# A change to a kernel

A Trainium2 kernel in raw Bass. Each change is traced through the code before it is run; then its result is given, and at the end why.

## The inputs

From the reference program:

~~~python
kernel_name = 'mk_gnn_preln_d2_gnn_r8_f19c20'
~~~

The reference program's inputs, by name, type and shape:

~~~text
x: float32 [6250, 128]
src: int32 [206250]
dst: int32 [206250]
edge_attr_64: float32 [206250, 64]
L0_gnn_W1: float32 [128, 128]
L0_gnn_b1: float32 [128]
L0_gnn_W2: float32 [128, 128]
L0_gnn_b2: float32 [128]
L1_gnn_u: float32 [64, 64]
L1_gnn_w1: float32 [256, 256]
L1_gnn_b1: float32 [256]
L1_gnn_w2: float32 [256, 256]
L1_gnn_b2: float32 [256]
L1_gnn_w3: float32 [256, 128]
L1_gnn_b3: float32 [128]
~~~

## The kernel

This version passes the check below. Parts that the changes do not touch are left out, as marked.

~~~python
import itertools
from contextlib import ExitStack
import concourse.bass as bass
from concourse import mybir
ALU = mybir.AluOpType
ACT = mybir.ActivationFunctionType
AX = mybir.AxisListType
F32 = mybir.dt.float32
F16 = mybir.dt.float16
I32 = mybir.dt.int32
I16 = mybir.dt.int16
P = 128
N, F = 6250, 128
E = 206250
HI = -(-N // P)
NP = HI * P
# ... lines 17 to 29 left out
NB = NG // BG
BN = BG * GN
# ... lines 32 to 51 left out
EF = 64
HOT = AQ * AC * AW + EF - AW
# ... lines 54 to 67 left out
AROUNDS = -(-NP // AW)
assert OVER % AC == 0 and 0 < OVER < AE and TURNS * AQ * AU == AT and AU % AS == 0
def build(nc, x, src, dst, attr, W1, b1, W2, b2, u, w1, c1, w2, c2, w3, c3, out):
    with ExitStack() as top:
        def sb(name, shape, dt, ctx=top):
            return ctx.enter_context(nc.sbuf_tensor(name, shape, dt))
        def ps(name, shape, ctx):
            return ctx.enter_context(nc.psum_tensor(name, shape, F32))
        def sem(name, ctx=top):
            return ctx.enter_context(nc.semaphore(name))
        def scratch(name, shape, dt):
            return nc.dram_tensor(name, shape, dt, kind="Internal").ap()
# ... lines 80 to 86 stand in the diff
        pstart = sb("pstart", [TP, FETCHES], F32)
        pcode = sb("pcode", [TP, FETCHES], F32)
# ... lines 89 to 95 left out
        W1_sb = sb("W1_sb", [P, F], F32)
        agg = sb("agg", [2 * EF, NP + AW], F32)
# ... lines 98 to 123 left out
        def inverse_root(ch, y, root, d, t):
            ch.link(nc.vector.reciprocal(y, root))
            ch.link(nc.vector.tensor_tensor(t, y, y, ALU.mult))
            ch.link(nc.vector.tensor_tensor(t, t, d, ALU.mult))
# ... lines 128 to 149 left out
        TB = 4
        BATCH = [(k, min(TB, HI - k)) for k in range(0, HI, TB)]
# ... lines 152 to 163 left out
        g_all = sb("g_all", [P, HI, 2, F], F16)
        g_hi, g_lo = g_all[:, :, 0, :], g_all[:, :, 1, :]
        operand_ctx = top.enter_context(ExitStack())
        scaled = sb("scaled", [P, 2, GB, F], F32, operand_ctx)
        gap = sb("gap", [P, 6 * F], F32, operand_ctx)
        h = sb("h", [P, HI, F], F32, operand_ctx)
        with ExitStack() as ph:
# ... lines 171 to 192 left out
            most_i = sb("most_i", [1, 1], I32, ph)
            rnd = sb("rnd", [1, 1], F32, ph)
# ... lines 195 to 202 stand in the diff
            hi_n = sb("hi_n", [TP, FETCHES, PN], I32, ph)
            turn_n = sb("turn_n", [TP, FETCHES, PN], F32, ph)
# ... lines 205 to 207 left out
            arows = sb("arows", [P, AU, AQ, AC, EF], F32, ph)
# ... lines 209 to 215 left out
            tp = ps("tp1", [P, 2, 512], ph)
            agg_p = ps("agg_p", [P, AS, 512], ph)
            heads_p = agg_p[:, :, :].rearrange("p b n -> p (b n)")
# ... lines 219 to 230 stand in the diff
            s_const = sem("s_const", ph)
            s_codes = sem("s_codes", ph)
# ... lines 233 to 257 left out
            s_shift = sem("s_shift", ph)
            s_w = sem("s_w1", ph)
# ... lines 260 to 271 left out
            s_norm_p = sem("s_norm_p", ph)
            s_norm = sem("s_norm", ph)
# ... lines 274 to 288 left out
            def _(sp):
# ... lines 290 to 338 left out
                sp.wait_ge(s_w, 32)
            @block.gpsimd
            def _(pool):
# ... lines 342 to 381 left out
                nc.gpsimd.tensor_scalar(sdis[:, :], dis[:, :], SC1, 0.0, ALU.mult, ALU.add).then_inc(s_sdis, 1)
# ... lines 383 to 401 left out
            def _(dve):
# ... lines 403 to 411 left out
                def add_unit(r, i, k):
# ... lines 413 to 416 left out
                    for q in range(AQ):
                        dve.wait_ge(s_moved, n * AQ + (q + AS * AQ))
                        nc.vector.tensor_tensor(agg[:, bass.ds(at[q], AW)], agg[:, bass.ds(at[q], AW)],
                                                agg_p[:, k % AS, q * EF:q * EF + AW], ALU.add).then_inc(s_moved, 1)
# ... lines 421 to 425 left out
                nc.vector.tensor_scalar(ident[:, :], rel[:, :], 0.0, None, ALU.is_equal).then_inc(s_iota, 1)
# ... lines 427 to 435 left out
                nc.vector.tensor_scalar(tgt[:, :], tgt[:, :], -0.5, None, ALU.add).then_inc(s_heads_b, 1)
# ... lines 437 to 451 left out
                for n in range(UNITS_A):
# ... lines 453 to 463 left out
                    elif m == 7:
# ... lines 465 to 468 left out
                        nc.vector.tensor_scalar(var[:, :], mean_var[:, :, 1], EPS, None, ALU.add).then_inc(s_var, 1)
                    elif m == 19:
                        dve.wait_ge(s_root, 1)
                        inverse_root(ch, rstd[:, :], root[:, :], var[:, :], tmp[:, :])
                        nc.vector.scalar_tensor_tensor(out=shift[:, :], in0=mean_var[:, :, 0], scalar=-1.0,
                                                       in1=rstd[:, :], op0=ALU.mult, op1=ALU.mult).then_inc(s_shift, 1)
# ... lines 475 to 482 left out
                    elif m == 8:
                        dve.wait_ge(s_w, 32)
                        nc.vector.tensor_tensor(square[:, :], W1_sb[:, :], W1_sb[:, :], ALU.mult).then_inc(s_square, 1)
# ... lines 486 to 501 left out
                    elif m == 20:
                        dve.wait_ge(s_recounted, HI)
                        ch.link(nc.vector.tensor_scalar(cnt2[:, :], sign2[:, :], 0.5, SR / 2.0, ALU.mult, ALU.add))
                        nc.vector.scalar_tensor_tensor(out=cnt[:, 0:HI], in0=cnt[:, 0:HI], scalar=float(SR),
                                                       in1=cnt2[:, :], op0=ALU.mult, op1=ALU.add).then_inc(s_first, 1)
                    elif m == 22:
# ... lines 508 to 511 left out
                        nc.vector.tensor_scalar(deg[:, :], deg[:, :], 1.0, 1.0, ALU.add, ALU.max).then_inc(s_var, 1)
# ... lines 513 to 537 left out
                    elif m == 21:
                        dve.wait_ge(s_norm, 1)
# ... lines 540 to 552 left out
                with dve.If(rounds > 1):
                    with dve.Fori(1, rounds) as r:
                        nc.vector.tensor_scalar(iota_w[:, :], iota_w[:, :], float(AW), None, ALU.add).then_inc(s_turn, 1)
                        nc.vector.tensor_scalar(base_i[:, :], base_i[:, :], AW, NP, ALU.add, ALU.min).then_inc(s_turn, 1)
# ... lines 557 to 566 left out
            def _(act):
# ... lines 568 to 593 left out
                act.dma_start(W1_sb[:, :], W1).then_inc(s_w, 16)
                with nc.allow_non_contiguous_dma(reason="a bias, one element per partition"):
                    act.dma_start(b1_sb[:, :], b1.rearrange("(p a) -> p a", a=1)).then_inc(s_w, 16)
                for f, (t, c, n) in enumerate(AFILL):
                    act.wait_ge(s_aturned, f + 1)
                    nc.scalar.copy(relT[:, t:AT:2, c:c + n].rearrange("p q c -> p c q"),
# ... lines 600 to 609 left out
                nc.scalar.activation(root[:, :], var[:, :], ACT.Sqrt).then_inc(s_root, 1)
                act.wait_ge(s_norm_p, 1)
                nc.scalar.activation(norm[:, :], norm_p[:, :], ACT.Sqrt).then_inc(s_norm, 1)
                act.wait_ge(s_shift, 1)
                for i, (k, n) in enumerate(BATCH):
                    for c in range(k, k + n):
# ... lines 616 to 626 stand in the diff
                    if i == 2:
                        act.wait_ge(s_pads, 2)
# ... lines 629 to 636 left out
                def scale(q):
# ... lines 638 to 640 left out
                    for c in range(n):
                        ins = nc.scalar.activation(scaled[:, q % 2, c, :], h[:, k + c, :], ACT.Identity,
                                                   scale=sdis[:, k + c:k + c + 1])
                    ins.then_inc(s_scaled, 1)
                    act.wait_ge(s_scaled, q + 1)
                    nc.scalar.copy(g_hi[:, k:k + n, :], scaled[:, q % 2, 0:n, :]).then_inc(s_hi, 1)
                act.wait_ge(s_stored, 48)
                act.wait_ge(s_sdis, 1)
# ... lines 649 to 655 stand in the diff
                def sum_unit(r, i, k):
                    n = (r * TURNS + i) * AU + k
# ... lines 658 to 660 left out
                    for q in range(AQ):
                        for c in range(AC):
                            e = (q * AC + c) * AW
                            t = c % 2 * EF
                            ins = nc.tensor.matmul(agg_p[t:t + EF, k % AS, q * EF:(q + 1) * EF], arows[:, k, q, c, :],
                                                   hot[:, k % AS, e:e + EF], start=(c < 2), stop=(c >= AC - 2))
                    ins.then_inc(s_summed, 1)
                pe.wait_ge(s_iota, 3)
                for f, (t, c, n) in enumerate(AFILL):
# ... lines 670 to 672 left out
                    for k in range(n):
                        ins = nc.tensor.transpose(tp[:, f % 2, k * AH:(k + 1) * AH],
                                                  arel[:, t, :].rearrange("q (p c) -> q c p", c=AC)[:, c + k, :],
                                                  ident[0:AH, 0:AH])
                    ins.then_inc(s_aturned, 1)
                for t in range(2):
                    nc.tensor.transpose(last_p[:, t * AH:(t + 1) * AH], arel[:, t, AE - 1:AE], ident[0:AH, 0:AH]
# ... lines 680 to 686 left out
                for n in range(UNITS_A):
                    sum_unit(0, n // AU, n % AU)
                    m = n - 2 * AU
                    if m == 9:
                        pe.wait_ge(s_square, 2)
                        nc.tensor.matmul(norm_p[:, :], square[:, :], ones_p[:, :], start=True, stop=True
# ... lines 693 to 698 stand in the diff
                        nc.tensor.matmul(next_p[:, :], corner[:, :], cnt[:, 1:HI + 1], start=False, stop=True
                                         ).then_inc(s_small_p, 2)
                        nc.tensor.transpose(firstT_p[:, :], cnt[:, 0:HI], ident[:, :]).then_inc(s_small_p, 1)
                    elif m == 23:
                        pe.wait_ge(s_next, 1)
                        nc.tensor.transpose(nextT_p[:, :], next_sb[:, :], ident[:, :]).then_inc(s_small_p, 1)
                    elif m == 25:
                        pe.wait_ge(s_dis, 1)
                        pe.wait_ge(s_mxT, 1)
                        nc.tensor.transpose(disT_p[:, :], dis[:, :], ident[:, :]).then_inc(s_small_p, 1)
                        nc.tensor.transpose(mx_p[:, :], mxT[:, :], ident[0:HI, 0:HI]).then_inc(s_small_p, 1)
                    elif m == 28:
                        pe.wait_ge(s_startT, 16)
                        pe.wait_ge(s_disT, 1)
                        nc.tensor.transpose(start_p[:, :], startT[:, 0:TP * PN:PN], ident[0:FETCHES, 0:FETCHES]
# ... lines 714 to 722 left out
        GP, GN4 = BN // 4, 4
        TURN = [NB - 2, NB - 1] + list(range(NB - 2))
# ... lines 725 to 727 left out
        M1, M2 = w1.shape[1] // P, w2.shape[1] // P
        assert M1 == M2 and DONE[NB] == HI
        KU = F + EF
        HALVES = [(range(i, i + GN4 // 2), slice(i * GP, (i + GN4 // 2) * GP)) for i in range(0, GN4, GN4 // 2)]
# ... lines 732 to 737 left out
        total = sb("total", [P, NP], F32)
        g2 = total[:, :].bitcast(F16).rearrange("p (c s f) -> p c s f", s=2, f=F)
        total2 = g_all[:, :, :, :].rearrange("p c s f -> p (c s f)").bitcast(F32)
        h0 = ql_1[:, :, :, :, :].rearrange("p h k s t -> p h (k s t)").rearrange("p h (c f) -> p h c f", f=F)
        uv = sb("uv", [P, 2, 4, F], F32)
# ... lines 743 to 746 left out
        z1 = sb("z1", [P, M1, BN], F32)
        a1 = sb("a1", [P, M1, BN], F32)
        z2 = sb("z2", [P, M2, BN], F32)
        a2 = sb("a2", [P, M2, BN], F32)
        hT = sb("hT2", [P, BN], F32)
        yT = sb("yT", [P, BN], F32)
# ... lines 753 to 765 stand in the diff
        u_sb = sb("u_sb", [EF, 1], F32)
        c1_sb = sb("c1_sb", [P, M1], F32)
# ... lines 768 to 775 stand in the diff
        with ExitStack() as ph:
            loops_set = sem("loops_set", ph)
            win_p = ps("win_p", [P, 4, 512], ph)
            dense_p = ps("dense_p", [P, 2, 512], ph)
            code_p = ps("code_p", [P, 2, 2, TP], ph)
            lin_p = ps("lin_p", [P, 4, F], ph)
# ... lines 782 to 784 left out
            y_p = win_p[0:GP, 0, 0:GN4 * F].rearrange("p (k f) -> p k f", f=F)
            half_p = [code_p[:, 0, :, :].rearrange("p k w -> p (k w)"), dense_p[:, 0, 0:BN // 2]]
            ylast_p = [lin_p[0:GP, 0:GN4 // 2, :],
                       dense_p[0:GP, 1, 0:GN4 // 2 * F].rearrange("p (k f) -> p k f", f=F)]
            s_w = sem("s_w2", ph)
# ... lines 790 to 793 left out
            s_c1 = sem("s_c1", ph)
            s_pad = sem("s_pad2", ph)
            turned = sem("turned", ph)
# ... lines 797 to 809 left out
            small_ready = [sem(f"small_ready{h}", ph) for h in range(2)]
            stored = [sem(f"stored{h}", ph) for h in range(2)]
            xh_ready = sem("xh_ready", ph)
            across_ready = [sem(f"across_ready{h}", ph) for h in range(2)]
            joined = sem("joined", ph)
            h_halved = sem("h_halved", ph)
# ... lines 816 to 835 left out
            s_chain = sem("s_chain", ph)
            s_stage = sem("s_stage", ph)
# ... lines 838 to 844 stand in the diff
                eng.sem_inc(s_stage, 1)
                eng.wait_ge(s_stage, 5 * n)
            class Rounds:
                def __init__(self, layer):
                    self.layer = layer
                    self.turned = sem(f"turned_r{layer}", ph)
# ... lines 851 to 863 left out
                def gpsimd(self, pool, rounds):
                    def fetch(r, i, h):
                        gate(pool, self.turned, r * NB + i * 2 + (h + 1))
# ... lines 867 to 869 left out
                    def next_round(r):
                        nc.gpsimd.tensor_scalar(start_1[:, :], start_1[:, :], float(P), float(E), ALU.add, ALU.min
# ... lines 872 to 958 left out
                def tensor(self, pe, rounds, g):
                    def turn_codes(r, b, h):
# ... lines 961 to 965 left out
                        ins.then_inc(self.turned, 1)
# ... lines 967 to 997 left out
                    pe.sem_inc(self.turned, 2)
# ... lines 999 to 1017 left out
            def _(sp):
                def load_weights():
                    sp.dma_start(W_sb[:, :], W2).then_inc(s_w, 16)
                    sp.dma_start(w1a[:, :], w1[0:F, :]).then_inc(s_w, 16)
                    for t in range(2):
                        sp.dma_start(w1b[t * EF:(t + 1) * EF, :], w1[F:KU, :]).then_inc(s_w, 16)
                    sp.dma_start(w1u[:, :], w1[KU:KU + EF, :]).then_inc(s_w, 16)
# ... lines 1025 to 1030 stand in the diff
                        sp.dma_start(b2_row[:, :], b2.rearrange("(a n) -> a n", a=1).to_broadcast([P, F])
                                     ).then_inc(s_w, 16)
                        sp.dma_start(c3_sb[:, :], c3.rearrange("(p a) -> p a", a=1)).then_inc(s_vec, 16)
                        sp.dma_start(c2_sb[:, :], c2.rearrange("(m p) -> p m", p=P)).then_inc(s_vec, 16)
                def load_x(e):
                    b, h = TURN[e], e % 2
                    n = (min((b + 1) * BN, N) - b * BN) // GP
                    sp.dma_start(xt[0:GP, h, 0:n, :],
                                 x[b * BN:b * BN + n * GP, :].rearrange("(k p) f -> p k f", p=GP)
                                 ).then_inc(small_ready[h], 16)
                    if n < GN4:
# ... lines 1042 to 1051 stand in the diff
                        sp.wait_ge(joined, e - 1)
                    else:
                        sp.wait_ge(lo_ready, NB)
                    for t in range(2):
                        sp.dma_start(across[t * EF:(t + 1) * EF, h, :],
                                     agg[(1 - t) * EF:(2 - t) * EF, b * BN:(b + 1) * BN]
                                     ).then_inc(across_ready[h], 16)
                def small_loads(e):
# ... lines 1060 to 1068 stand in the diff
                        next_stage(sp, n)
                    load_weights()
                    for e in range(NB):
                        load_across(e)
                        small_loads(e)
                with sp.Else():
                    load_x(0)
                    load_x(1)
# ... lines 1077 to 1085 stand in the diff
                    load_across(1)
                    for e in range(2, NB):
                        sp.wait_ge(dense2_done, e - 1)
                        sp.wait_ge(saved[TURN[e] % 2], 16 * (TURN[e] // 2 + 1))
                        sp.dma_start(adj[:, e % 2, :, :], adj_d[:, :, TURN[e] * BN:(TURN[e] + 1) * BN]
                                     ).then_inc(adj_ready[e % 2], 16)
                        small_loads(e)
                        load_across(e)
                sp.wait_ge(s_vec, 16 * 2)
# ... lines 1095 to 1105 stand in the diff
                    b, h = TURN[e], e % 2
                    n = (min((b + 1) * BN, N) - b * BN) // GP
                    if e == NB - 1:
                        for i, (ks, cols) in enumerate(HALVES):
                            pool.wait_ge(y_added, e + i + 1)
                            pool.dma_start(out[b * BN + cols.start:b * BN + cols.stop, :]
                                           .rearrange("(k p) f -> p k f", p=GP),
                                           xt[0:GP, h, ks[0]:ks[-1] + 1, :]).then_inc(stored[h], 16)
                        return
                    pool.wait_ge(y_added, e + 1)
                    pool.dma_start(out[b * BN:b * BN + n * GP, :].rearrange("(k p) f -> p k f", p=GP),
                                   xt[0:GP, h, 0:n, :]).then_inc(stored[h], 16)
                    if n < GN4:
                        pool.dma_start(out[b * BN + n * GP:N, :], xt[0:N - b * BN - n * GP, h, n, :]
# ... lines 1120 to 1139 left out
                with pool.Else():
# ... lines 1141 to 1144 left out
                    for b in range(2, NB):
                        pool.wait_ge(turned, b - 1)
# ... lines 1147 to 1159 left out
                            pcode[:, b * 2:b * 2 + 2].unsqueeze(2).to_broadcast([TP, 2, P - PN]), ALU.subtract
                        ).then_inc(relative1, 1)
# ... lines 1162 to 1167 stand in the diff
                def vectors():
                    nc.vector.tensor_scalar(scale_own[:, :], dis[:, :], inv[:, 0:1], None, ALU.mult).then_inc(s_ident, 1)
                    nc.vector.tensor_scalar(scale_next[:, :], dis[:, :], scale2[:, 0:1], None, ALU.mult
                                            ).then_inc(s_ident, 1)
                def small_vectors():
                    dve.wait_ge(s_small, 1)
                    dve.wait_ge(s_w, 16 * W_LOADS)
# ... lines 1175 to 1180 stand in the diff
                    dve.wait_ge(lin1_done, t + 1)
                    dve.wait_ge(s_ident, VECTORS)
# ... lines 1183 to 1185 left out
                    for k in range(DONE[t + 1] - c):
                        ins = nc.vector.scalar_tensor_tensor(
                            out=uv[:, t % 2, k, :], in0=lin_p[:, k, :], scalar=scale_own[:, c + k:c + k + 1],
                            in1=b1_row[:, :], op0=ALU.mult, op1=ALU.add)
# ... lines 1190 to 1195 left out
                def join(e):
                    b, h = TURN[e], e % 2
                    dve.wait_ge(across_ready[h], 32 * (e // 2 + 1))
                    nc.vector.tensor_tensor(agg[:, b * BN:(b + 1) * BN], agg[:, b * BN:(b + 1) * BN],
                                            across[:, h, :], ALU.add).then_inc(joined, 1)
                def finish_halves(e, h):
# ... lines 1202 to 1204 left out
                    for z, a, z_ready, a_ready in ((z1, a1, z1_ready, a1_ready), (z2, a2, z2_ready, a2_ready)):
                        for i, (ks, cols) in enumerate(HALVES):
                            for q in range(M1):
                                dve.wait_ge(z_ready, (e + i) * M1 + (q + 1))
                                nc.vector.scalar_tensor_tensor(out=a[:, q, cols], in0=z[:, q, cols], scalar=SLOPE,
                                                               in1=z[:, q, cols], op0=ALU.mult, op1=ALU.max
                                                               ).then_inc(a_ready, 1)
                    for i, (ks, cols) in enumerate(HALVES):
                        dve.wait_ge(y_done, e + i + 1)
                        of = slice(ks[0], ks[-1] + 1)
                        nc.vector.tensor_tensor(xt[0:GP, h, of, :], xt[0:GP, h, of, :], ylast_p[i], ALU.add
                                                ).then_inc(y_added, 1)
                def finish(e):
                    b, h = TURN[e], e % 2
                    step = [0]
                    def link(ins):
                        step[0] += 1
# ... lines 1222 to 1228 stand in the diff
                        ins = nc.vector.scalar_tensor_tensor(
                            out=hl[0:GP, k, :], in0=lin_p[0:GP, k, :], scalar=scale_out[0:GP, b * 4 + k:b * 4 + k + 1],
                            in1=b2_row[0:GP, :], op0=ALU.mult, op1=ALU.add).then_inc(t_ready, 1)
                    dve.wait_ge(t_ready, (e + 1) * GN4)
                    dve.wait_ge(xh_ready, e + 1)
                    link(nc.vector.scalar_tensor_tensor(out=xt[0:GP, h, :, :], in0=hl[0:GP, :, :], scalar=0.0,
                                                        in1=xt[0:GP, h, :, :], op0=ALU.max, op1=ALU.add))
                    for k in range(GN4):
                        step[0] += 1
                        nc.vector.bn_stats(stats[0:GP, k, :], xt[0:GP, h, k, :]).then_inc(s_chain, 1)
                    dve.wait_ge(s_chain, e * CHAIN + step[0])
                    for k in range(GN4):
# ... lines 1241 to 1243 left out
                    nc.vector.tensor_scalar(var[0:GP, :], mean_var[0:GP, :, 1], EPS, None, ALU.add
                                            ).then_inc(var_ready, 1)
                    dve.wait_ge(root_ready, e + 1)
                    link(nc.vector.reciprocal(rstd[0:GP, :], root[0:GP, :]))
                    link(nc.vector.tensor_tensor(tmp[0:GP, :], rstd[0:GP, :], rstd[0:GP, :], ALU.mult))
                    link(nc.vector.tensor_tensor(tmp[0:GP, :], tmp[0:GP, :], var[0:GP, :], ALU.mult))
                    link(nc.vector.tensor_scalar(tmp[0:GP, :], tmp[0:GP, :], -0.5, 1.5, ALU.mult, ALU.add))
                    link(nc.vector.tensor_tensor(rstd[0:GP, :], rstd[0:GP, :], tmp[0:GP, :], ALU.mult))
                    nc.vector.scalar_tensor_tensor(out=shift[0:GP, :], in0=mean_var[0:GP, :, 0], scalar=-1.0,
                                                   in1=rstd[0:GP, :], op0=ALU.mult, op1=ALU.mult
# ... lines 1254 to 1259 left out
                    for z, a, z_ready, a_ready in ((z1, a1, z1_ready, a1_ready), (z2, a2, z2_ready, a2_ready)):
                        for q in range(M1):
                            dve.wait_ge(z_ready, e * M1 + (q + 1))
                            nc.vector.scalar_tensor_tensor(out=a[:, q, :], in0=z[:, q, :], scalar=SLOPE,
                                                           in1=z[:, q, :], op0=ALU.mult, op1=ALU.max
# ... lines 1265 to 1268 left out
                    nc.vector.tensor_tensor(xt[0:GP, h, :, :], xt[0:GP, h, :, :], y_p[:, :, :], ALU.add
                                            ).then_inc(y_added, 1)
                nc.vector.memset(xt[:, 1, GN4 - 1, :], 0.0).then_inc(s_pad, 1)
                nc.vector.tensor_copy(ident16[:, :], ident[:, :]).then_inc(s_ident, 1)
# ... lines 1273 to 1322 left out
            def _(act):
                def take_codes(b):
                    act.wait_ge(turned, b + 1)
# ... lines 1326 to 1331 left out
                def take_block(b):
                    act.wait_ge(dense_done, b + 1)
                    nc.scalar.copy(total[:, b * BN:(b + 1) * BN], dense_p[:, b % 2, 0:BN]).then_inc(taken, 1)
                def high(t):
# ... lines 1336 to 1343 left out
                    nc.scalar.copy(g2[:, c:c + n, 0, :], uv[:, t % 2, 0:n, :]).then_inc(hi_ready, 1)
                def keep_own(sums, n):
                    for i, (k, m) in enumerate(BATCH):
                        act.wait_ge(own_done, n * len(BATCH) + i + 1)
                        nc.scalar.copy(sums[:, k * P:(k + m) * P], dense_p[:, i % 2, 0:m * P]).then_inc(own_kept, 1)
                def take(e):
# ... lines 1350 to 1352 left out
                    nc.scalar.copy(tot[:, e % 2, :], dense_p[:, e % 2, 0:BN]).then_inc(tot_ready, 1)
                def finish_halves(e, h):
# ... lines 1355 to 1359 left out
                    for z, bias, zp_done, z_ready in ((z1, c1_sb, z1p_done, z1_ready),
                                                      (z2, c2_sb, z2p_done, z2_ready)):
                        for i, (ks, cols) in enumerate(HALVES):
                            for q in range(M1):
                                act.wait_ge(zp_done, (e + i) * M1 + (q + 1))
                                nc.scalar.activation(z[:, q, cols], win_p[:, i * M1 + q, 0:BN // 2], ACT.Identity,
# ... lines 1366 to 1370 left out
                def finish(e):
                    h = e % 2
                    act.wait_ge(var_ready, e + 1)
                    nc.scalar.activation(root[0:GP, :], var[0:GP, :], ACT.Sqrt).then_inc(root_ready, 1)
# ... lines 1375 to 1378 left out
                    for k in range(GN4):
                        ins = nc.scalar.activation(hl[0:GP, k, :], xt[0:GP, h, k, :], ACT.Relu,
                                                   bias=shift[0:GP, k:k + 1], scale=rstd[0:GP, k:k + 1])
                    ins.then_inc(hl_ready, 1)
                    for z, bias, zp_done, z_ready in ((z1, c1_sb, z1p_done, z1_ready),
                                                      (z2, c2_sb, z2p_done, z2_ready)):
                        for q in range(M1):
                            act.wait_ge(zp_done, e * M1 + (q + 1))
# ... lines 1387 to 1391 left out
                with act.If(rounds > 1):
# ... lines 1393 to 1399 left out
                    keep_own(total2, 1)
                    next_stage(act, 4)
# ... lines 1402 to 1408 stand in the diff
                    take_codes(0)
                    for b in range(NB):
# ... lines 1411 to 1414 left out
                        for j in range(BG):
                            for k in range(GW):
                                n = b * WINDOWS + j * GW + k
                                act.wait_ge(built, n + 1)
                                nc.scalar.copy(adj[:, b % 2, :, j * GN + k * WN:j * GN + (k + 1) * WN],
# ... lines 1420 to 1424 left out
                                high(b - 2)
                    for t in (NB - 2, NB - 1):
# ... lines 1427 to 1433 stand in the diff
            @block.tensor
            def _(pe):
                def turn_codes(b):
# ... lines 1437 to 1439 left out
                    for k in range(2):
                        for t in range(2):
                            ins = nc.tensor.transpose(code_p[:, t, k, :], ql_1[:, b % 2, k, :, t], ident[0:TP, 0:TP])
                    ins.then_inc(turned, 1)
# ... lines 1444 to 1468 left out
                def first_linear(t):
# ... lines 1470 to 1472 left out
                    for k in range(DONE[t + 1] - c):
                        ins = nc.tensor.matmul(lin_p[:, k, :], total[:, (c + k) * P:(c + k + 1) * P], W1_sb[:, :],
                                               start=True, stop=True)
                    ins.then_inc(lin1_done, 1)
                def small_products():
                    pe.wait_ge(s_w, 16 * W_LOADS)
# ... lines 1479 to 1485 stand in the diff
                        if n * len(BATCH) + i >= 2:
                            pe.wait_ge(own_kept, n * len(BATCH) + i - 1)
# ... lines 1488 to 1491 left out
                        ins.then_inc(own_done, 1)
                def stages(e, sums):
# ... lines 1494 to 1500 stand in the diff
                            pe.wait_ge(tot_ready, e + 1)
                        for k in range(GN4):
                            of = (tot[:, h, k * GP:(k + 1) * GP] if sums is None
                                  else sums[:, b * BN + k * GP:b * BN + (k + 1) * GP])
                            ins = nc.tensor.matmul(lin_p[0:GP, k, :], of, W_sb[:, :], start=True, stop=True)
                        ins.then_inc(lin_done, 1)
                    def attributes():
# ... lines 1508 to 1510 left out
                        for q in range(M1):
                            rows = slice(q * EF, (q + 1) * EF)
                            nc.tensor.matmul(zz_p[:, q, :], w1b[rows, q * P:(q + 1) * P],
                                             agg[rows, b * BN:(b + 1) * BN], start=True, stop=False)
                    def turn_back():
# ... lines 1516 to 1518 left out
                        for k in range(GN4):
                            ins = nc.tensor.transpose(turn_p[:, k * GP:(k + 1) * GP], hl[0:GP, k, :],
                                                      ident[0:GP, 0:GP])
                        ins.then_inc(turn_done, 1)
                    def mlp1():
                        pe.wait_ge(hT_ready, e + 1)
                        for q in range(M1):
                            nc.tensor.matmul(zz_p[:, q, :], w1a[:, q * P:(q + 1) * P], hT[:, :],
                                             start=False, stop=True).then_inc(z1p_done, 1)
                    def mlp2():
                        for k in range(M1):
                            pe.wait_ge(a1_ready, e * M1 + (k + 1))
                            for q in range(M2):
                                if k == 0 and q > 0:
                                    pe.wait_ge(z1_ready, e * M1 + (q + 1))
                                ins = nc.tensor.matmul(zz_p[:, q, :], w2_sb[:, k, q * P:(q + 1) * P],
                                                       a1[:, k, :], start=(k == 0), stop=(k == M1 - 1))
                                if k == M1 - 1:
                                    ins.then_inc(z2p_done, 1)
                    def mlp3():
                        for k in range(M2):
                            pe.wait_ge(a2_ready, e * M2 + (k + 1))
                            ins = nc.tensor.matmul(yT_p[:, :], w3_sb[:, k, :], a2[:, k, :],
# ... lines 1542 to 1549 left out
                def last_stages(sums):
# ... lines 1551 to 1572 left out
                    for i, (ks, cols) in enumerate(HALVES):
                        for k in range(M1):
                            pe.wait_ge(a1_ready, (e + i) * M1 + (k + 1))
                            for q in range(M2):
                                if k == 0 and q > 0:
                                    pe.wait_ge(z1_ready, (e + i) * M1 + (q + 1))
# ... lines 1579 to 1583 left out
                    for i, (ks, cols) in enumerate(HALVES):
                        for k in range(M2):
                            pe.wait_ge(a2_ready, (e + i) * M2 + (k + 1))
# ... lines 1587 to 1675 left out
~~~

## The check

Each version is built for the chip and then run in the instruction-level simulator with its race detector on. The run must end, and the outputs must be finite and agree with the reference within bounds. A version can fail by a data race, a semaphore race, a deadlock, NaN or inf, wrong values, a read of memory that it has not written, or a refusal by the build. The simulator fills memory that was never written with NaN and refuses most reads of bytes that still belong to an earlier tile.

## Change 1, to the kernel above

~~~diff
--- before.py
+++ after.py
@@ -80,7 +80,7 @@
         ql_d = scratch("ql_d", (EP, 2), F32)
         first_d = scratch("first_d", (NP,), F32)
         dis_d = scratch("dis_d", (NP,), F32)
-        h_d = scratch("h_d", (NP, F), F32)
+        rs_d = scratch("rs_d", (2 * NP,), F32)
         adj_d = scratch("adj_d", (P, HI, NP), F16)
         ident = sb("ident", [P, P], F32)
         dis = sb("dis", [P, HI], F32)
@@ -195,8 +195,11 @@
             cap = sb("cap", [1, AROUNDS], F32, ph)
             stats = sb("stats1", [P, HI, 6], F32, ph)
             mean_var = sb("mean_var1", [P, HI, 2], F32, ph)
-            var, root, tmp, rstd, shift, deg, droot, dtmp, sdis = (sb(f"{n}_x", [P, HI], F32, ph) for n in (
-                "var", "root", "tmp", "rstd", "shift", "deg", "droot", "dtmp", "sdis"))
+            var, root, tmp, deg, droot, dtmp, sdis = (sb(f"{n}_x", [P, HI], F32, ph) for n in (
+                "var", "root", "tmp", "deg", "droot", "dtmp", "sdis"))
+            rs = sb("rs", [P, 2, HI], F32, ph)
+            rstd, shift = rs[:, 0, :], rs[:, 1, :]
+            rsT = sb("rsT", [2 * HI, P], F32, ph)
             square = sb("square", [P, F], F32, ph)
             ones = sb("ones", [1, P], F32, ph)
             node_i = sb("node_i", [TP, FETCHES, PN], I32, ph)
@@ -219,12 +222,16 @@
             small_p = ps("small_p", [P, 2, 512], ph)
             next_p = small_p[:, 0, 0:HI]
             mx_p = small_p[0:1, 0, 64:64 + HI]
-            norm_p = ps("norm_p", [P, 1], ph)
+            rank_p = ps("rank_p", [P, 512], ph)
+            norm_p = rank_p[:, 0:1]
+            rsT_p = rank_p[0:2 * HI, 3 * P:4 * P]
             last_p = small_p[0:1, 0, 256:256 + AT]
             firstT_p, nextT_p, disT_p = (small_p[0:HI, 1, k * P:(k + 1) * P] for k in range(3))
             start_p = small_p[0:TP, 1, 3 * P:3 * P + FETCHES]
             s_h = sem("s_h1", ph)
-            s_h_d = sem("s_h_d", ph)
+            s_rsT_p = sem("s_rsT_p", ph)
+            s_rsT = sem("s_rsT", ph)
+            s_rs_d = sem("s_rs_d", ph)
             s_edges = sem("s_edges", ph)
             s_iota = sem("s_iota", ph)
             s_targets = sem("s_targets", ph)
@@ -616,11 +623,11 @@
                         ins = nc.scalar.activation(h[:, c, :], h[:, c, :], ACT.Relu, bias=shift[:, c:c + 1],
                                                    scale=rstd[:, c:c + 1])
                     ins.then_inc(s_h, 1)
-                    if i % 4 == 0:
-                        c = max(k - 3 * TB, 0)
-                        act.wait_ge(s_h, i + 1)
-                        act.dma_start(h_d[c * P:(k + n) * P, :].rearrange("(c p) f -> p c f", p=P), h[:, c:k + n, :]
-                                      ).then_inc(s_h_d, 16)
+                    if i == 7:
+                        act.wait_ge(s_rsT_p, 1)
+                        nc.scalar.copy(rsT[:, :], rsT_p[:, :]).then_inc(s_rsT, 1)
+                        act.wait_ge(s_rsT, 1)
+                        act.dma_start(rs_d.rearrange("(r p) -> r p", p=P), rsT[:, :]).then_inc(s_rs_d, 16)
                     if i == 4:
                         act.wait_ge(s_var, 2)
                         nc.scalar.activation(droot[:, :], deg[:, :], ACT.Sqrt).then_inc(s_root, 1)
@@ -649,7 +656,8 @@
                 for q in range(len(SPLIT)):
                     scale(q)
                 hold_rounds(act, "act", s_most)
-                act.wait_ge(s_h_d, 16 * -(-len(BATCH) // 4))
+                act.wait_ge(s_h, len(BATCH))
+                act.wait_ge(s_rs_d, 16)
             @block.tensor
             def _(pe):
                 pe.sem_inc(s_summed, AU)
@@ -693,6 +701,11 @@
                                          ).then_inc(s_norm_p, 1)
                     elif m == 10:
                         rounds = attr_rounds(pe)
+                    elif m == 22:
+                        pe.wait_ge(s_shift, 1)
+                        pe.wait_ge(s_norm, 1)
+                        nc.tensor.transpose(rsT_p[:, :], rs[:, :, :].rearrange("p t c -> p (t c)"), ident[:, :]
+                                            ).then_inc(s_rsT_p, 1)
                     elif m == 21:
                         pe.wait_ge(s_first, 1)
                         nc.tensor.matmul(next_p[:, :], below[:, :], cnt[:, 0:HI], start=True, stop=False)
@@ -753,13 +766,13 @@
         hl = sb("hl", [P, GN4, F], F32)
         xt = sb("xt", [P, 2, GN4, F], F32)
         late = adj_all[:, 2 * HI * BN:2 * HI * BN + 2 * GU * UP * MV].bitcast(F32)
-        used = itertools.accumulate((2 * BN, F, M1 * P, M1 * P, M1 * P, M1 * M2 * P, M2 * F, F, GP, NB * 4), initial=0)
+        used = itertools.accumulate((2 * BN, F, M1 * P, M1 * P, M1 * P, M1 * M2 * P, M2 * F, F, GP, GP, NB * 4), initial=0)
         cuts = list(used)
         assert cuts[-1] <= GU * UP * MV
-        tot, W_sb, w1a, w1b, w1u, w2_sb, w3_sb, b2_row, dis_g, scale_out = (
+        tot, W_sb, w1a, w1b, w1u, w2_sb, w3_sb, b2_row, dis_g, rs_g, scale_out = (
             late[:, a:b] for a, b in zip(cuts, cuts[1:]))
         tot = tot.rearrange("p (h n) -> p h n", h=2)
-        w1u, dis_g = w1u[0:EF, :], dis_g[0:NB * 4, :]
+        w1u, dis_g, rs_g = w1u[0:EF, :], dis_g[0:NB * 4, :], rs_g[0:2 * NB * 4, :]
         w2_sb = w2_sb.rearrange("p (m n) -> p m n", m=M1)
         w3_sb = w3_sb.rearrange("p (m n) -> p m n", m=M2)
         b1_row = sb("b1_row", [P, F], F32)
@@ -768,8 +781,8 @@
         c2_sb = sb("c2_sb", [P, M2], F32)
         c3_sb = sb("c3_sb", [P, 1], F32)
         ident16 = sb("ident16", [P, P], F16)
-        scale_own = sb("scale_own", [P, HI], F32)
-        scale_next = sb("scale_next", [P, HI], F32)
+        rs_half = sb("rs_half", [P, 2, NB * 4], F32)
+        scale_own, scale_next = rs_half[:, 0, 0:HI], rs_half[:, 1, 0:HI]
         stats = sb("stats", [P, GN4, 6], F32)
         mean_var = sb("mean_var", [P, GN4, 2], F32)
         var, root, rstd, tmp, shift = (sb(f"{n}_l", [P, GN4], F32) for n in ("var", "root", "rstd", "tmp", "shift"))
@@ -838,7 +851,7 @@
             own_done = sem("own_done", ph)
             own_kept = sem("own_kept", ph)
             CHAIN = 16 + 3 * GN4
-            W_LOADS = 11
+            W_LOADS = 12
             VECTORS = 3
             def next_stage(eng, n):
                 eng.drain()
@@ -1025,6 +1038,7 @@
                     sp.dma_start(w2_sb[:, :, :], w2.rearrange("(m p) n -> p m n", p=P)).then_inc(s_w, 16)
                     sp.dma_start(w3_sb[:, :, :], w3.rearrange("(m p) n -> p m n", p=P)).then_inc(s_w, 16)
                     sp.dma_start(dis_g[:, :], dis_d.rearrange("(g p) -> g p", p=GP)).then_inc(s_w, 16)
+                    sp.dma_start(rs_g[:, :], rs_d.rearrange("(r p) -> r p", p=GP)).then_inc(s_w, 16)
                     with nc.allow_non_contiguous_dma(reason="vectors, one element per partition"):
                         sp.dma_start(u_sb[:, :], u[0:1, :].rearrange("a n -> n a")).then_inc(s_w, 16)
                         sp.dma_start(c1_sb[:, :], c1.rearrange("(m p) -> p m", p=P)).then_inc(s_w, 16)
@@ -1042,10 +1056,6 @@
                         sp.wait_ge(s_pad, 1)
                         sp.dma_start(xt[0:N - b * BN - n * GP, h, n, :], x[b * BN + n * GP:N, :]
                                      ).then_inc(small_ready[h], 16)
-                def load_h(e):
-                    b, h = TURN[e], e % 2
-                    sp.dma_start(h0[:, h, :, :], h_d[b * BN:(b + 1) * BN, :].rearrange("(k p) f -> p k f", p=GP)
-                                 ).then_inc(small_ready[h], 16)
                 def load_across(e):
                     b, h = TURN[e], e % 2
                     if e >= 2:
@@ -1060,9 +1070,7 @@
                     h = e % 2
                     if e >= 2:
                         sp.wait_ge(stored[h], 16 * (e // 2) + (16 if h else 0))
-                        sp.wait_ge(xh_ready, e - 1)
                     load_x(e)
-                    load_h(e)
                 sp.dma_start(b1_row[:, :], b1.rearrange("(a n) -> a n", a=1).to_broadcast([P, F])).then_inc(s_row, 16)
                 with sp.If(held["sp"] > 1):
                     for n in range(1, 6):
@@ -1077,9 +1085,6 @@
                     for b in range(NB - 2):
                         sp.wait_ge(evicted, (b + 1) * WINDOWS)
                         sp.dma_start(adj_d[:, :, b * BN:(b + 1) * BN], adj[:, b % 2, :, :]).then_inc(saved[b % 2], 16)
-                    for h in range(2):
-                        sp.wait_ge(turned, NB - 1 + h)
-                        load_h(h)
                     sp.wait_ge(built, NB * WINDOWS)
                     load_weights()
                     load_across(0)
@@ -1095,11 +1100,17 @@
             @block.gpsimd
             def _(pool):
                 def add_half(e):
-                    h = e % 2
-                    pool.wait_ge(small_ready[h], 32 * (e // 2 + 1) + (16 if h else 0))
-                    nc.gpsimd.tensor_scalar(out=h0[:, h, :, :], in0=h0[:, h, :, :], scalar1=0.5, scalar2=0.0,
-                                            op0=ALU.mult, op1=ALU.add).then_inc(h_halved, 1)
-                    pool.wait_ge(h_halved, e + 1)
+                    b, h = TURN[e], e % 2
+                    pool.wait_ge(s_c1, 4)
+                    pool.wait_ge(small_ready[h], 16 * (e // 2 + 1) + (16 if h else 0))
+                    for k in range(GN4):
+                        g = b * GN4 + k
+                        nc.gpsimd.tensor_scalar(h0[:, h, k, :], xt[0:GP, h, k, :], rs_half[0:GP, 0, g:g + 1],
+                                                rs_half[0:GP, 1, g:g + 1], ALU.mult, ALU.add).then_inc(h_halved, 1)
+                    pool.wait_ge(h_halved, e * (GN4 + 1) + GN4)
+                    nc.gpsimd.tensor_scalar(out=h0[:, h, :, :], in0=h0[:, h, :, :], scalar1=0.0, scalar2=0.0,
+                                            op0=ALU.max, op1=ALU.add).then_inc(h_halved, 1)
+                    pool.wait_ge(h_halved, (e + 1) * (GN4 + 1))
                     nc.gpsimd.tensor_tensor(out=xt[0:GP, h, :, :], in0=xt[0:GP, h, :, :], in1=h0[:, h, :, :], op=ALU.add
                                             ).then_inc(xh_ready, 1)
                 def store(e):
@@ -1162,6 +1173,7 @@
                         pool.wait_ge(relative1, b * 2 + 1)
                         nc.gpsimd.tensor_scalar(ql_1[:, h, :, 0:P - PN, 0], ql_1[:, h, :, 0:P - PN, 0], float(CLIP), None, ALU.min
                                                 ).then_inc(relative1, 1)
+                    pool.wait_ge(turned, NB)
                     outputs()
             @block.vector
             def _(dve):
@@ -1175,6 +1187,8 @@
                     nc.vector.tensor_tensor(c1_sb[:, :], c1_sb[:, :], lin_p[:, 0, 0:M1], ALU.add).then_inc(s_c1, 1)
                     nc.vector.tensor_scalar(scale_out[0:GP, :], lin_p[0:GP, 1, 0:NB * 4], inv2[0:GP, 0:1], 0.5,
                                             ALU.mult, ALU.mult).then_inc(s_c1, 1)
+                    nc.vector.tensor_scalar(rs_half[0:GP, :, :].rearrange("p t g -> p (t g)"),
+                                            lin_p[0:GP, 2, 0:2 * NB * 4], 0.5, None, ALU.mult).then_inc(s_c1, 1)
                     nc.vector.tensor_scalar(b2_row[:, :], b2_row[:, :], 0.5, None, ALU.mult).then_inc(s_c1, 1)
                 def add_bias(t):
                     c = DONE[t]
@@ -1222,7 +1236,7 @@
                         ins.then_inc(s_chain, 1)
                         dve.wait_ge(s_chain, e * CHAIN + step[0])
                     dve.wait_ge(lin_done, e + 1)
-                    dve.wait_ge(s_c1, 3)
+                    dve.wait_ge(s_c1, 4)
                     if e >= 1:
                         dve.wait_ge(turn_done, e)
                     for k in range(GN4):
@@ -1402,7 +1416,7 @@
                     general[1].scalar(act, rounds)
                     next_stage(act, 5)
                     act.wait_ge(s_vec, 16 * 2)
-                    act.wait_ge(s_c1, 3)
+                    act.wait_ge(s_c1, 4)
                     for e in range(NB):
                         finish(e)
                 with act.Else():
@@ -1427,7 +1441,7 @@
                         take_block(t)
                         high(t)
                     act.wait_ge(s_vec, 16 * 2)
-                    act.wait_ge(s_c1, 3)
+                    act.wait_ge(s_c1, 4)
                     for e in range(NB):
                         take(e)
                         finish(e)
@@ -1479,7 +1493,8 @@
                     for q in range(M1):
                         nc.tensor.matmul(lin_p[:, 0, q:q + 1], w1u[:, q * P:(q + 1) * P], u_sb[:, :],
                                          start=True, stop=True)
-                    nc.tensor.transpose(lin_p[0:GP, 1, 0:NB * 4], dis_g[:, :], ident[0:NB * 4, 0:NB * 4]
+                    nc.tensor.transpose(lin_p[0:GP, 1, 0:NB * 4], dis_g[:, :], ident[0:NB * 4, 0:NB * 4])
+                    nc.tensor.transpose(lin_p[0:GP, 2, 0:2 * NB * 4], rs_g[:, :], ident[0:2 * NB * 4, 0:2 * NB * 4]
                                         ).then_inc(s_small, 1)
                 def sum_own(g, n):
                     for i, (k, m) in enumerate(BATCH):
@@ -1494,7 +1509,7 @@
                     b, h = TURN[e], e % 2
                     def linear():
                         if e == 0:
-                            pe.wait_ge(s_c1, 3)
+                            pe.wait_ge(s_c1, 4)
                         else:
                             pe.wait_ge(t_ready, e * GN4)
                         if sums is None:
~~~

### Trace

1. The hunks in order.
- DRAM `h_d` becomes `rs_d` (2*NP,).
- `rstd` and `shift` become views of `rs`; `rsT` is new.
- `norm_p` and `rsT_p` share the bank of `rank_p`; `s_rsT_p`, `s_rsT`, `s_rs_d` replace `s_h_d`.
- ACT loses the `h_d` stores and their `s_h` waits. At `i == 7` it copies and stores `rsT`, with two waits at its end.
- PE gains a transpose at `m == 22`.
- `late` gains `rs_g`; `scale_own` and `scale_next` become views of `rs_half`; `W_LOADS` is 12.
- SP loads `rs_g`; `load_h` goes, with its `turned` and `xh_ready` waits.
- Pool `add_half` rebuilds h from x, and waits `turned` NB before `outputs()`.
- DVE writes `rs_half`; `s_c1` waits become 4; PE adds a transpose into `lin_p[0:GP, 2, ...]`.

2. Sizes. HI = 49 and NP = 6272. The value of BN stands in an omitted line; `dense_p[:, b % 2, 0:BN]` caps it at 512, and BN = 448, NB = 14, GP = 112, NB*4 = 56 fits the printed shapes. `rsT` is [98, 128]. Its DRAM image is t*6272 + c*128 + p, that is t*NP + node. Reading with p=GP gives 112 rows, r = t*56 + g, node = g*112 + p. `rs_g[0:112]` has width 112, and its transpose fills `lin_p[0:112, 2, 0:112]`, inside F = 128 columns. `rs_half` [P, 2, 56] flattens to 112 columns. For b = 13, k = 3 the index g = 55 is the last.

3. Bank of `rank_p`. The norm matmul writes column 0, and the transpose writes columns 384 to 511 later. Could the transpose collide with ACT reading `norm_p`? `pe.wait_ge(s_norm, 1)` is met only by the completed Sqrt. The later `rsT_p` copy follows `s_rsT_p`, and nothing printed writes `rank_p` afterwards. `rank_p` takes 2 KiB. The printed tensors are tp 2 banks, `agg_p` AS banks, `small_p` 2; AS is omitted, but the old 4-byte `norm_p` beside them already required AS ≤ 3, so one whole bank fits if no unseen PSUM tensor stands there.

4. Who writes `rs` before PE reads it? `inverse_root` writes `rstd`, and `shift` follows with `s_shift`. PE waits for `s_shift` 1, so both halves are complete. Operand [128, 98], identity [128, 128], output [98, 128]: legal. All 49 columns are written; pad nodes give variance plus EPS if their x rows are filled, as the old h computation also needed.

5. Does the new meeting at `i == 7` hang? ACT must reach `s_norm` and run the root Sqrt before batch 0; both stand ahead of the loop. DVE posts `shift` at m 19, which needs `s_root`. PE's new block at m 22 waits only for those two. ACT at `i == 4` already waits for `s_var` 2, posted by DVE at m 22. BATCH has 13 entries, so `i == 7` exists and UNITS_A reaches m 28. No cycle appears.

6. The old code waited `s_h` 13 at i = 12, just before the scales read h on the same engine. Is that read now unordered? Lines 638 to 640 and SPLIT are omitted. The `s_rsT` 1 wait at i = 7 follows an ACT copy issued after batch 7, so chunks 0 to 31 are complete. `scale(0)` reads the first group; each scale then runs `act.wait_ge(s_scaled, q + 1)`, whose increment sits on an instruction after batch 12. The Trainium skill's PSUM page states that ScalarE's queue is strict FIFO, and the kernel's batch increments sit on the last instruction only. Thus `scale(1)` onward finds all 13 batches complete. Provided the first group starts at chunk 0 and ends by chunk 31, this closes.

7. `rs_d` is stored after `s_rsT` 1, and ACT waits `s_rs_d` 16 before the block ends. The second phase loads it afterwards. This keeps the DRAM write ahead of the read.

8. Weight count: W2 1, w1a 2, w1b 4, w1u 5, w2 6, w3 7, dis_g 8, rs_g 9, u 10, c1 11, b2 12. W_LOADS = 12 agrees, and the wait requires 192. With M1 = 2, the `late` sum is 2968 words against 2856 before; the values of `GU`, `UP` and `MV` on its assert's right side are omitted. SBUF grows by 512 bytes in the first phase and 56 bytes for the views in the second, which is small.

9. `s_small` rides on the second transpose, after the first on PE. DVE increments `s_c1` four times: c1, `scale_out`, `rs_half`, b2. Pool, ACT, PE and DVE wait 4. Both PE transposes and the q matmuls write disjoint columns of `lin_p` and none accumulates, so cleared written-bits do no harm.

10. `rs_half` overwrites `scale_own` and `scale_next`. Are their reads finished? `add_bias` reads `scale_own` on DVE before its later small work. The reader of `scale_next` is in omitted lines. The first layer's low half must follow ACT's high half, and SP waits `lo_ready` NB, but the call position of `small_vectors` is unprinted. No printed line shows an overlap.

11. `small_ready` counts. For e = 0 the wait is 16, with one load. For e = 1, b = 13 has n = 426 // 112 = 3, two DMAs and a wait of 32. For e = 3 the wait is 48; for e = 13, 16*7 + 16 = 128 after seven loads plus the extra. SP loads x for e only after `stored[h]` of e - 2, so another load cannot fill the count. Rows 90 to 111 of the pad slot come from the DVE memset behind `s_pad`.

12. `h_halved`: five per e. At e = 0 the waits are 4 and 5; at e = 1, 9 and 10; at e = 13, 69 and 70. Rewriting `h0[:, h]` at e + 2 follows the x load, which follows the store, `y_added` and thus `xh_ready` of e, so the removed `xh_ready` wait is not missed. The values are max(0.5*(x*rstd + shift), 0), equal to half of the old h. All Pool operands are SBUF.

13. `h0` aliases `ql_1`, which PE transposes. In the Else branch `pool.wait_ge(turned, NB)` replaces SP's wait: `turn_codes` posts one per block, so 14 means all reads are done. The other branch arrives through the five-stage barrier. Pool holds no later work that DVE needs for `s_c1`; the wait for 4 depends on SP loads, PE, DVE and ACT.

14. Nothing printed fails. The riskiest new access is Pool's write of `h0` over `ql_1`, closed by `pool.wait_ge(turned, NB)`; the unseen `scale_next` readers and the `late` assert leave the remaining doubt. The forecast is a pass.

Verdict before the run: it passes the check (chance of passing: 77 in 100).

### Result

The version passed the check. It also gave the right result on a Trainium2 chip.

## Why change 1 passed

A near version failed with a data race:

~~~text
PsumBankConflict: PSUM bank conflict (core 0): PE WRITE(rank_p) and the earlier Activation READ(rank_p) both use PSUM bank 7, partitions 0-31, and nothing orders them: the earlier instruction is Activation instruction #123 and engine PE is only synchronized with Activation instructions through #122.
Prior Instruction I-4241 : ACT Activation wait:S[s_norm_p]>=1 out=[dt.float32@norm_set:[[1, 128], [1, 1]]] in=[dt.float32@rank_p_set:[[512, 128], [1, 1]], 0, 1, 0] func=ActivationFunctionType.Sqrt  update:S[s_norm]++1
[cut]
~~~

From that version to this one:

~~~diff
--- before.py
+++ after.py
@@ -704,4 +704,5 @@
                     elif m == 22:
                         pe.wait_ge(s_shift, 1)
+                        pe.wait_ge(s_norm, 1)
                         nc.tensor.transpose(rsT_p[:, :], rs[:, :, :].rearrange("p t c -> p (t c)"), ident[:, :]
                                             ).then_inc(s_rsT_p, 1)
~~~

`rsT_p` and `norm_p` are disjoint columns of one PSUM tensor, `rank_p`: columns 384 to 511 and column 0. The deciding rule is in the Trainium skill's PSUM page: two engines must be ordered by bank and 32-partition quadrant, not by address. The message applies it to bank 7, partitions 0-31.

In the near version PE waited only for `pe.wait_ge(s_shift, 1)` before its transpose. `shift` depends, through `inverse_root`, on the ACT Sqrt that posts `s_root`. The norm Sqrt, `nc.scalar.activation(norm[:, :], norm_p[:, :], ACT.Sqrt)`, is issued after that one, so `s_shift` says nothing about it. The message agrees: PE is synchronized with ACT through #122, while the read of `rank_p` is #123. It does not print the PE instruction, but likely it is the `rsT_p` transpose, since the norm matmul is what posts `s_norm_p`.

The line that differs, `pe.wait_ge(s_norm, 1)`, is met only by the increment on the norm Sqrt itself, so the read of column 0 has finished before PE writes the bank. The next access, ACT's copy from `rsT_p`, waits for `s_rsT_p`. No cycle arises, because ACT posts `s_norm` before the BATCH loop in which it waits for `s_rsT_p`.

The trace in hindsight. Step 3 decided it: it asked whether the transpose could meet ACT's read of `norm_p` and closed that with `pe.wait_ge(s_norm, 1)`, the line the near version lacked. Recounted: 12 weight loads, 2968 words against 2856, `small_ready` 128 and `h_halved` 69 and 70 at e = 13.

Step 14 named a different access, Pool's write of `h0` over `ql_1`, as the riskiest; no near run tests that one. Steps 3, 6, 10 and 13 rested partly on left-out lines: the other PSUM tensors, `SPLIT`, the readers of `scale_next`, and Pool's other work. The pass settles these for the build, the `late` assert included, and for the simulator on the paths that this run took; the correct chip result is separate evidence.

To carry over. When a small PSUM tensor becomes a column slice of a bank that another engine's instruction also uses, check that the new writer waits for the old reader's own completion. A wait whose chain ends at an earlier instruction of the reading engine does not cover it.
